# A change to a kernel

A Trainium2 kernel in raw Bass. Each change is traced through the code before it is run; then its result is given, and at the end why.

## The kernel

This version passes the check below. Parts that the changes do not touch are left out, as marked.

~~~python
import concourse.bass as bass
from concourse import mybir
from contextlib import ExitStack
def adaln_moe_two_layers(
    nc: bass.Bass,
    x: bass.AP,
    subj: bass.AP,
    lang: bass.AP,
    c0_w: bass.AP,
    c0_b: bass.AP,
    f0_router: bass.AP,
    f0_gate_up: bass.AP,
# ... lines 13 to 31 left out
    out: bass.AP,
):
# ... lines 34 to 39 stand in the diff
    ds = bass.ds
    P = 128
    T, H = x.shape
    B = subj.shape[1]
    S = T // B
    NSUB = c0_w.shape[0]
    E0, _, F0x2 = f0_gate_up.shape
    F0 = F0x2 // 2
    C0 = F0 // P
    NLANG = c1_b2.shape[0]
    A = c1_w1.shape[1] // NLANG
    E1, _, F1 = f1_w1.shape
    C1 = F1 // P
    TOP_K = 2
    CAP = min(max(4, -(-TOP_K * 5 * T // (4 * E1))), T)
# ... lines 55 to 58 left out
    NT = T // P
    G = 4
    NG = NT // G
    GB = G * P // S
    GP = G * P
    QB = P // S
    NBLK = NT + E0 - 1
    NBLKP = -(-NBLK // 4) * 4
    U = 2
    UP = U * P
    GPE = CAP // UP
    NQ = E1 * GPE
# ... lines 71 to 73 left out
    HID = NLANG * A
    NCH = -(-HID // P)
    TAIL = HID - (NCH - 1) * P
    LASTK = TAIL + NLANG
    KROWS = [P] * (NCH - 1) + [LASTK]
    assert CAP % UP == 0 and TAIL % 32 == 0 and NG % 2 == 0 and E1 % 2 == 0 and GPE % 2 == 1
    rows0 = nc.dram_tensor("rows0", (NBLKP * P, ROW), fp32).ap()
    back0 = nc.dram_tensor("back0", (T, H), fp32).ap()
    rows1 = nc.dram_tensor("rows1", (E1 * CAP, ROW), fp32).ap()
    back1 = nc.dram_tensor("back1", (TOP_K * T, H), fp32).ap()
    x_g = x.rearrange("(g i p) h -> g p i h", p=P, i=G)
    out_g = out.rearrange("(g i p) h -> g p i h", p=P, i=G)
    back0_g = back0.rearrange("(g i p) h -> g p i h", p=P, i=G)
# ... lines 87 to 90 left out
    with ctx:
        def sb(name, shape, dt=fp32):
            return ctx.enter_context(nc.sbuf_tensor(name, shape, dt))
        def sem(name):
            return ctx.enter_context(nc.semaphore(name))
        acc = sb("acc", [P, NT, H])
        featT = sb("featT", [P, T])
        disp = sb("disp", [P, NT, ROW])
        c0w = sb("c0w", [P, NSUB * H])
        w_gu = sb("w_gu", [P, E0 * F0x2])
        w_dn = sb("w_dn", [P, E0 * C0 * H])
        shg = sb("shg", [P, F0])
        shu = sb("shu", [P, F0])
        shd = sb("shd", [P, C0, H])
        rt0 = sb("rt0", [P, E0])
        rt1 = sb("rt1", [P, E1])
# ... lines 107 to 113 stand in the diff
        sw2 = sb("sw2", [P, C1, H])
# ... lines 115 to 125 stand in the diff
        GX = 4 * F1
        grp_x = [w_gu[:, GX + k * U * ROW:GX + (k + 1) * U * ROW].rearrange("p (u r) -> p u r", r=ROW)
                 for k in range(NX)]
# ... lines 129 to 134 stand in the diff
        blk_y = [sb(f"blk_y{s}", [P, H]) for s in range(4)]
        blk_i = [sb(f"blk_i{s}", [P, 1], i32) for s in range(4)]
# ... lines 137 to 143 left out
        ident = sb("ident", [P, P])
# ... lines 145 to 147 left out
        subjI = sb("subjI", [NSUB, B], i32)
        langI = sb("langI", [NLANG, B], i32)
# ... lines 150 to 157 stand in the diff
        c0bT = sb("c0bT", [P, B])
        gamT = sb("gamT", [P, B])
        betT = sb("betT", [P, B])
        RT = NT // 4
# ... lines 162 to 170 left out
        before = sb("before", [P, E1], bf16)
# ... lines 172 to 184 left out
        padF = sb("padF", [P, E0])
        endE = sb("endE", [P, E0])
        ones_f = sb("ones_f", [P, E0])
# ... lines 188 to 195 stand in the diff
        rstd = [sb(f"rstd{k}", [P, G]) for k in range(2)]
        nmr = [sb(f"nmr{k}", [P, G]) for k in range(2)]
        epsc = sb("epsc", [P, 1])
        PS = [ctx.enter_context(nc.psum_tensor(f"PS{i}", [P, 512], fp32)) for i in range(8)]
        x_ld = [sem(f"x_ld{g}") for g in range(NG)]
        ld_small = sem("ld_small")
        ld_c0w = sem("ld_c0w")
        ld_tab = sem("ld_tab")
# ... lines 204 to 206 left out
        ld_l1 = sem("ld_l1")
        zero0 = sem("zero0")
        zero1 = sem("zero1")
        poolk = sem("poolk")
        dch = sem("dch")
        dve_ready = sem("dve_ready")
        pe_tab = sem("pe_tab")
# ... lines 214 to 230 left out
        blocks0 = sem("blocks0")
# ... lines 232 to 249 left out
        e_ix = sem("e_ix")
        y0_ld = [sem(f"y0_ld{k}") for k in range(4)]
# ... lines 252 to 257 stand in the diff
        b_var = sem("b_var")
        b_std = sem("b_std")
# ... lines 260 to 278 left out
        s_dn = sem("s_dn")
        s_ac = sem("s_ac")
# ... lines 281 to 288 stand in the diff
        q_oc = sem("q_oc")
        q_ix = sem("q_ix")
# ... lines 291 to 296 left out
        mm = nc.tensor.matmul
        def at(ap, i):
            return ap[i] if isinstance(i, int) else ap[ds(i, 1)].squeeze(0)
        def tile(buf, i):
# ... lines 301 to 310 stand in the diff
            for g in range(1, NG):
                sp.dma_start(acc[:, g * G:(g + 1) * G, :], x_g[g]).then_inc(x_ld[g], 16)
# ... lines 313 to 319 stand in the diff
                             zrow[:, 0:zw]).then_inc(zero0, 16)
            sp.dma_start(w_gu[:, :].rearrange("p (e f) -> p e f", e=E0),
# ... lines 322 to 330 left out
            sp.wait_ge(dve_ready, 1)
            sp.dma_start(a_w1[:, 0:HID], c1_w1).then_inc(ld_l1, 16)
            for c in range(NCH - 1):
                sp.dma_start(a_w2[:, c, :], c1_w2[c * P:(c + 1) * P, :]).then_inc(ld_l1, 16)
                sp.dma_start(a_b1[:, c:c + 1], c1_b1[c * P:(c + 1) * P, :]).then_inc(ld_l1, 16)
            c = NCH - 1
            sp.dma_start(a_w2[0:TAIL, c, :], c1_w2[c * P:HID, :]).then_inc(ld_l1, 16)
            sp.dma_start(a_w2[TAIL:LASTK, c, :], c1_b2).then_inc(ld_l1, 16)
            sp.dma_start(a_b1[0:TAIL, c:c + 1], c1_b1[c * P:HID, :]).then_inc(ld_l1, 16)
            sp.dma_start(sw1[:, :], f1_sh_w1).then_inc(ld_l1, 16)
            sp.dma_start(sw2[:, :, :], f1_sh_w2.rearrange("(c p) h -> p c h", p=P)).then_inc(ld_l1, 16)
            sp.dma_start(sb1[:, :], f1_sh_b1).then_inc(ld_l1, 16)
            sp.dma_start(sb2[:, :], f1_sh_b2.partition_broadcast(P)).then_inc(ld_l1, 16)
            def load_block(j, s, first=False):
# ... lines 345 to 347 left out
                sp.dma_start(blk_x[s][:, :], at(rows0_b, j)).then_inc(bx_ld[s], 16)
# ... lines 349 to 351 left out
            with sp.Fori(0, NBLKP // 4 - 1) as it:
                for s in range(4):
                    load_block(it * 4 + (4 + s), s)
            for s in range(4):
                sp.wait_ge(by_st[s], 16 * (NBLKP // 4))
# ... lines 357 to 377 stand in the diff
            for m in range(NX):
                load_group(m, m, first=True)
# ... lines 380 to 389 stand in the diff
                sp.wait_ge(gy_st[k], 16 * U * (NQ // 2))
            for g in range(NG):
                for k in range(TOP_K):
                    sp.dma_start(back[k][g], back1_g[k, g]).then_inc(fy_ld[g], 16)
            for g in range(NG):
                sp.wait_ge(f_ac, g + 1)
                sp.dma_start(out_g[g], acc[:, g * G:(g + 1) * G, :]).then_inc(o_st, 16)
            sp.wait_ge(o_st, 16 * NG)
# ... lines 398 to 412 stand in the diff
            gp.memset(rst1[:, :].rearrange("p (e i) -> p e i", i=RT)[:, :, 0:1], 0.0).then_inc(poolk, 1)
            gp.iota(rowI[:, :], pattern=[[1, 1]], base=0, channel_multiplier=1).then_inc(poolk, 1)
            gp.iota(codes[:, :], pattern=[[-P, NT]], base=FAR, channel_multiplier=-1,
                    allow_small_or_imprecise_dtypes=True).then_inc(poolk, 1)
            gp.iota(revE[:, :], pattern=[[-1, E0]], base=E0, channel_multiplier=0,
                    allow_small_or_imprecise_dtypes=True).then_inc(poolk, 1)
            gp.iota(baseE[:, :], pattern=[[CAP, E1]], base=-DROP, channel_multiplier=0,
                    allow_small_or_imprecise_dtypes=True).then_inc(poolk, 1)
            gp.iota(jrow[:, :], pattern=[[P, NBLKP]], base=0, channel_multiplier=0,
# ... lines 422 to 428 stand in the diff
            pool.wait_ge(poolk, 19)
            gp.tensor_copy(disp[:, :, H:ROW], codes[:, :].unsqueeze(2)).then_inc(codes0, 1)
            pool.wait_ge(zero0, 16 * (NBLKP // 4))
# ... lines 432 to 440 left out
            with pool.Fori(0, NBLKP // 4) as it:
                for s in range(4):
                    pool.wait_ge(e_oc, it * 4 + (s + 1))
# ... lines 444 to 477 left out
        def _(eng):
            sc = nc.scalar
            def cp(dst, src):
                return sc.activation(dst, src, ACT.Copy)
# ... lines 482 to 505 left out
            for n in range(NG):
                for c in range(C0):
                    eng.wait_ge(pe_gu, 2 * C0 * n + 2 * c + 1)
                    if n >= 1:
                        eng.wait_ge(act_done, C0 * (n - 1) + c + 1)
# ... lines 511 to 515 left out
            def copy_xT(j, k):
                eng.wait_ge(e_xt, j + 1)
                cp(blk_xT[k][:, :], PS[5 + k][:, 0:P]).then_inc(e_xc, 1)
            def silu(j, k):
                eng.wait_ge(e_gu, j + 1)
                sc.activation(blk_s[k][:, :], PS[k][:, 0:F0], ACT.Silu).then_inc(e_sl, 1)
            def copy_aT(j, k):
                eng.wait_ge(e_ta, j + 1)
                cp(blk_aT[k][:, :], PS[2 + k][:, 0:F0]).then_inc(e_at, 1)
# ... lines 525 to 536 left out
            for j in range(NBLKP - 4, NBLKP):
                act_stage(j, j % 2, last=j == NBLKP - 1)
            copy_aT(NBLKP - 1, (NBLKP - 1) % 2)
# ... lines 540 to 546 stand in the diff
                   PS[6][:, :].rearrange("p (i h) -> p i h", h=H)).then_inc(b_tk, 1)
            def shared1_silu(n):
                for c in range(C1):
                    eng.wait_ge(s_gu, C1 * n + c + 1)
                    eng.wait_ge(b_w2, NG)
                    if n >= 2:
                        eng.wait_ge(s_dn, n - 1)
# ... lines 554 to 556 left out
            for n in range(NG + 2):
                if n + 1 < NG:
                    copy_x1(n + 1)
                if n < NG:
                    for c in range(NCH):
                        eng.wait_ge(b_w1, NCH * n + c + 1)
                        if n >= 2:
                            eng.wait_ge(b_w2, n - 1)
                        sc.activation(act[n % 2][0:KROWS[c], c, :], PS[1 + c][0:KROWS[c], :], ACT.Relu,
                                      bias=a_b1[0:KROWS[c], c:c + 1]).then_inc(b_rl, 1)
                if 1 <= n < NG + 1:
                    k = (n - 1) % 2
                    eng.wait_ge(b_var, n)
# ... lines 570 to 572 left out
                if 1 <= n < NG + 1:
                    eng.wait_ge(b_nb, n)
# ... lines 575 to 580 left out
            eng.wait_ge(ex_in, 1)
            sc.activation(t1[:, 0:NT * E1], t1[:, 0:NT * E1], ACT.Exp).then_inc(ex_out, 1)
            eng.preload_act_table(ACT.Silu)
            for n in range(1, NG):
# ... lines 585 to 608 stand in the diff
                    ins = sc.activation(back[1][g][:, i, :], back[1][g][:, i, :], ACT.Copy,
                                        scale=wk[:, 1, g * G + i:g * G + i + 1])
                ins.then_inc(f_sc, 1)
        @block.vector
        def _(dve):
            v = nc.vector
            chain = [0]
            def link(ins):
                chain[0] += 1
                ins.then_inc(dch, 1)
# ... lines 619 to 625 stand in the diff
            dve.wait_ge(poolk, 19)
            link(v.tensor_copy(rowF[:, :], rowI[:, :]))
            link(v.tensor_scalar(other[:, :], colL[:, :], rowF[0:NLANG, :], -BIG, ALU.not_equal, ALU.mult))
            dve.wait_ge(ld_tab, 16 * 7)
# ... lines 630 to 632 left out
            v.engine_nop().then_inc(dve_ready, 1)
            dve.wait_ge(pe_tab, 1)
# ... lines 635 to 650 left out
            for n in range(NG + 1):
                if n >= 1:
                    m = n - 1
                    dve.wait_ge(pe_ht, n)
                    v.tensor_tensor(featT[:, m * GP:n * GP].rearrange("p (b s) -> p b s", s=S),
                                    PS[5][:, :].rearrange("p (b s) -> p b s", s=S),
                                    bc(c0bT[:, m * GB:n * GB].unsqueeze(2), [P, GB, S]),
                                    ALU.add).then_inc(hT_done, 1)
# ... lines 659 to 663 left out
                if n >= 1:
                    dve.wait_ge(pe_l, n)
                    v.tensor_copy(lg[:, m * G * E0:n * G * E0], PS[6][:, 0:G * E0]).then_inc(lg_done, 1)
# ... lines 667 to 669 left out
            def glu0(n):
                for c in range(C0):
                    dve.wait_ge(sil_done, C0 * n + c + 1)
                    dve.wait_ge(pe_gu, 2 * C0 * n + 2 * c + 2)
                    if n >= 2:
                        dve.wait_ge(pe_dn, n - 1)
                    v.tensor_tensor(act[n % 2][:, c, :], PS[2 * c + 1][:, :], sil[:, c, :],
                                    ALU.mult).then_inc(act_done, 1)
            def add0(n):
                dve.wait_ge(pe_dn, n + 1)
                a = acc[:, n * G:(n + 1) * G, :]
                v.tensor_tensor(a, a, PS[4][:, :].rearrange("p (i h) -> p i h", h=H), ALU.add).then_inc(acc0, 1)
# ... lines 682 to 694 left out
            link(v.tensor_tensor(t3[:, :], t3[:, :], mask[:, :], ALU.mult))
            link(v.tensor_reduce(slotF[:, 0, :], by_t(t3[:, :], NT), AX.X, ALU.add))
            v.tensor_copy(slot[:, 0, :], slotF[:, 0, :]).then_inc(slots0, 1)
# ... lines 698 to 705 stand in the diff
                add0(n - 1)
            def index(j, s, turn, first=False):
                dve.wait_ge(bx_ld[s], turn * 16 + 16)
                if not first:
                    dve.wait_ge(by_st[s], turn * 16)
                v.tensor_scalar(blk_i[s][:, :], blk_x[s][:, H:ROW], -1.0, float(FAR), ALU.mult,
                                ALU.add).then_inc(e_ix, 1)
            def glu(j, k):
                dve.wait_ge(e_sl, j + 1)
                v.tensor_tensor(blk_a[k][:, :], PS[k][:, F0:F0x2], blk_s[k][:, :], ALU.mult).then_inc(e_ac, 1)
# ... lines 716 to 728 left out
            for j in range(NBLKP - 2, NBLKP):
                result(j, j % 4)
            dve.wait_ge(acc0, NG)
# ... lines 732 to 738 stand in the diff
                cols = slice(k * WE + i0 * E1, k * WE + (i0 + n) * E1)
                link(v.scalar_tensor_tensor(out=keep[:, cols], in0=pos, scalar=float(CAP), in1=mask[:, cols],
                                            op0=ALU.is_lt, op1=ALU.mult))
# ... lines 742 to 747 left out
                v.tensor_scalar(slot[:, k, i0:i0 + n], slotF[:, k, i0:i0 + n], float(DROP), None,
                                ALU.add).then_inc(slots1, 1)
            def first_choices(r):
                cols = slice(r * RT * E1, (r + 1) * RT * E1)
# ... lines 752 to 754 left out
            def first_slots(r):
# ... lines 756 to 758 left out
                    link(v.tensor_copy(before[:, :], last))
# ... lines 760 to 768 stand in the diff
                    first_slots((n - 3) * G // RT - 1)
                if 1 <= n < NG + 1:
# ... lines 771 to 773 left out
                    dve.wait_ge(x1_done, n)
# ... lines 775 to 784 left out
                if 2 <= n < NG + 2:
# ... lines 786 to 790 left out
                    v.tensor_tensor(f3, f3, bc(betT[:, g * GB:(g + 1) * GB].unsqueeze(2), [P, GB, S]),
                                    ALU.add).then_inc(b_xn, 1)
                if 1 <= n < NG + 1:
                    dve.wait_ge(b_std, n)
                    link(v.reciprocal(rstd[k][:, :], rstd[k][:, :]))
                    v.scalar_tensor_tensor(out=nmr[k][:, :], in0=mv[:, :, 0], scalar=-1.0, in1=rstd[k][:, :],
                                           op0=ALU.mult, op1=ALU.mult).then_inc(b_nb, 1)
# ... lines 798 to 811 left out
            v.tensor_tensor(te(t1[:, 0:WE], E1), te(lg[:, 0:WE], E1), bc(m1[:, :].unsqueeze(2), L3),
                            ALU.subtract).then_inc(ex_in, 1)
# ... lines 814 to 843 left out
            def q_index(k, turn):
# ... lines 845 to 870 stand in the diff
                    t = g * G + i
                    ins = v.scalar_tensor_tensor(out=acc[:, t, :], in0=back[0][g][:, i, :], scalar=wk[:, 0, t:t + 1],
                                                 in1=acc[:, t, :], op0=ALU.mult, op1=ALU.add)
                link(ins)
                dve.wait_ge(f_sc, g + 1)
                a = acc[:, g * G:(g + 1) * G, :]
                v.tensor_tensor(a, a, back[1][g], ALU.add).then_inc(f_ac, 1)
        @block.tensor
# ... lines 879 to 890 stand in the diff
                    pe.wait_ge(xT_done, n)
# ... lines 892 to 898 stand in the diff
                if n >= 1:
# ... lines 900 to 908 left out
                if n < NG:
# ... lines 910 to 912 left out
                    _, offs = nc.values_load_multi_w_load_instructions(
                        w0off[0:1, n * GB:(n + 1) * GB], engines=(mybir.EngineType.PE,), min_val=0,
                        max_val=(NSUB - 1) * H, skip_runtime_bounds_check_because="subjects are under NSUB")
# ... lines 916 to 957 left out
            mm(PS[5][:, :], ones_b[:, :], seen[:, :], start=False, stop=True).then_inc(pe_rank0, 1)
# ... lines 959 to 962 left out
            def x_tr(j, s, turn, k):
                pe.wait_ge(bx_ld[s], turn * 16 + 16)
                tr(PS[5 + k][:, 0:P], blk_x[s][:, 0:H]).then_inc(e_xt, 1)
            def gate_up(j, k, off):
                pe.wait_ge(e_xc, j + 1)
                mm(PS[k][:, :], blk_xT[k][:, :], w_gu[:, ds(off, F0x2)], start=True, stop=True).then_inc(e_gu, 1)
            def a_tr(j, k):
                pe.wait_ge(e_ac, j + 1)
                for c in range(C0):
                    last = tr(tile(PS[2 + k], c), tile(blk_a[k], c))
                last.then_inc(e_ta, 1)
            def down(j, k, off, first=False):
                pe.wait_ge(e_at, j + 1)
                if not first:
                    pe.wait_ge(e_oc, j - 1)
                for c in range(C0):
# ... lines 979 to 1029 stand in the diff
            WE = NT * E1
            def rank1(r):
                cols = slice(r * RT * E1, (r + 1) * RT * E1)
# ... lines 1033 to 1041 left out
            def shared1_up(n):
                for c in range(C1):
                    if n >= 1:
# ... lines 1045 to 1067 stand in the diff
                    rank1((n - 3) * G // RT - 1)
                if 1 <= n < NG + 1:
                    m = n - 1
                    pe.wait_ge(b_rl, NCH * n)
# ... lines 1072 to 1101 left out
            def shared1_down(n):
                pe.wait_ge(s_sl, C1 * (n + 1))
                if n >= 1:
                    pe.wait_ge(s_ac, n)
                for i in range(G):
                    for c in range(C1):
                        last = mm(tile(PS[4], i), tile(act[n % 2][:, c, :], i), sw2[:, c, :],
                                  start=c == 0, stop=c == C1 - 1)
                last.then_inc(s_dn, 1)
            shared1_down(0)
# ... lines 1112 to 1123 stand in the diff
            shared1_down(NG - 1)
            def q_tr(k, turn):
                pe.wait_ge(gx_ld[k], turn * 16 + 16)
                for u in range(U):
                    last = tr(tile(PS[0], u), grp_x[k][:, u, 0:H])
# ... lines 1129 to 1136 stand in the diff
                pe.wait_ge(q_sl, q * C1 + C1)
                if not first:
                    pe.wait_ge(q_oc, q - 1)
                for u in range(U):
                    for c in range(C1):
                        last = mm(PS[5 + k][:, u * P:(u + 1) * P], act[k][:, c, u * P:(u + 1) * P],
# ... lines 1143 to 1166 stand in the diff
def kernel(**inputs):
    import numpy as np
# ... lines 1169 to 1175 left out
    nl, _, na = lw1.shape
# ... lines 1177 to 1213 left out
~~~

## The check

Each version is built for the chip and then run in the instruction-level simulator with its race detector on. The run must end, and the outputs must be finite and agree with the reference within bounds. A version can fail by a data race, a semaphore race, a deadlock, NaN or inf, wrong values, a read of memory that it has not written, or a refusal by the build. The simulator fills memory that was never written with NaN and refuses most reads of bytes that still belong to an earlier tile. The race detector takes semaphore waits and drains, with what follows from them, as order. Queue order serves between TensorE's matmuls and transposes, except in the row-tile case below; on another engine it does not order a compute instruction's write after an earlier compute instruction's read, whatever the distance. It also counts as data races, when nothing orders them, two engines on one PSUM bank and 32-partition quadrant, reads included; two matmuls from different row tiles of one tiling mode into one bank and quadrant; and two Pool instructions in which different Q7 cores both read or both write the same 16 partitions, the cores being counted from each operand's start partition. A wait on an engine's compute instruction covers its earlier compute instructions. Most reads of SBUF or PSUM bytes last written under another tensor's name are refused, padding included.

## Change 1, to the kernel above

~~~diff
--- before.py
+++ after.py
@@ -34,6 +34,7 @@
     fp32 = mybir.dt.float32
     bf16 = mybir.dt.bfloat16
     i32 = mybir.dt.int32
+    fp32r = mybir.dt.float32r
     ALU = mybir.AluOpType
     ACT = mybir.ActivationFunctionType
     AX = mybir.AxisListType
@@ -107,7 +108,9 @@
         c0bs = sb("c0bs", [NSUB, H])
         gam = sb("gam", [NLANG, H])
         bet = sb("bet", [NLANG, H])
-        a_w1 = sb("a_w1", [P, (NCH - 1) * P + LASTK])
+        a_w1 = sb("a_w1", [P, NCH * P])
+        a_w1h = sb("a_w1h", [P, NCH * P], fp32r)
+        a_w1l = sb("a_w1l", [P, NCH * P], fp32r)
         a_w2 = sb("a_w2", [P, NCH, H])
         a_b1 = sb("a_b1", [P, NCH])
         sw1 = sb("sw1", [P, F1])
@@ -115,11 +118,13 @@
         sb1 = sb("sb1", [P, C1])
         sb2 = sb("sb2", [P, H])
         xT = [sb(f"xT{k}", [P, GP]) for k in range(2)]
+        xh = [sb(f"xh{k}", [P, GP], fp32r) for k in range(2)]
+        xl = [sb(f"xl{k}", [P, GP], fp32r) for k in range(2)]
         condS = sb("condS", [P, G, H])
         act = [sb(f"act{k}", [P, C1, GP]) for k in range(2)]
         sil = sb("sil", [P, C0, GP])
-        y0g = [sb(f"y0g{k}", [P, G, H]) for k in range(4)]
-        nrm = [sb(f"nrm{k}", [P, G, H]) for k in range(2)]
+        y0g = [w_dn[:, k * GP:(k + 1) * GP].rearrange("p (i h) -> p i h", h=H) for k in range(4)]
+        nrm = [c0w[:, k * GP:(k + 1) * GP].rearrange("p (i h) -> p i h", h=H) for k in range(2)]
         w1r = [w_gu[:, k * F1:(k + 1) * F1] for k in range(2)]
         w2r = [w_gu[:, (2 + k) * F1:(3 + k) * F1].rearrange("p (c h) -> p c h", c=C1) for k in range(2)]
         NX = GPE
@@ -129,6 +134,8 @@
         FX = GX + NX * U * ROW
         back = [[a[:, o + g * GP:o + (g + 1) * GP].rearrange("p (i h) -> p i h", h=H) for g in range(NG)]
                 for a, o in ((w_dn, 0), (w_gu, FX))]
+        w1h = [sb(f"w1h{k}", [P, F1], fp32r) for k in range(2)]
+        w1l = [sb(f"w1l{k}", [P, F1], fp32r) for k in range(2)]
         b1r = [sb(f"b1r{k}", [P, C1]) for k in range(2)]
         b2r = [sb(f"b2r{k}", [P, H]) for k in range(2)]
         blk_x = [sb(f"blk_x{s}", [P, ROW]) for s in range(4)]
@@ -150,8 +157,8 @@
         w0off = sb("w0off", [1, B], i32)
         rowI = sb("rowI", [P, 1], i32)
         rowF = sb("rowF", [P, 1])
-        colL = sb("colL", [NLANG, HID + NLANG])
-        other = sb("other", [NLANG, HID + NLANG], bf16)
+        colL = sb("colL", [NLANG, NCH * P])
+        other = sb("other", [NLANG, NCH * P], bf16)
         hot0 = sb("hot0", [NSUB, B])
         hot1 = sb("hot1", [NLANG, B])
         hot1b = sb("hot1b", [NLANG, B], bf16)
@@ -188,8 +195,7 @@
         jrow = sb("jrow", [1, NBLKP])
         cmpj = sb("cmpj", [1, NBLKP, E0 - 1])
         bexp = sb("bexp", [1, NBLKP])
-        guo = sb("guo", [1, NBLKP], i32)
-        dno = sb("dno", [1, NBLKP], i32)
+        w_at = sb("w_at", [1, NBLKP + 2, 2], i32)
         cnt1 = sb("cnt1", [P, E1])
         bn6 = sb("bn6", [P, G, 6])
         mv = sb("mv", [P, G, 2])
@@ -252,6 +258,8 @@
         x1_done = sem("x1_done")
         b_xt = sem("b_xt")
         b_xc = sem("b_xc")
+        b_xl = sem("b_xl")
+        b_ws = sem("b_ws")
         b_w1 = sem("b_w1")
         b_rl = sem("b_rl")
         b_w2 = sem("b_w2")
@@ -281,8 +289,11 @@
         gx_ld = [sem(f"gx_ld{k}") for k in range(NX)]
         gy_st = [sem(f"gy_st{k}") for k in range(2)]
         w_ld = [sem(f"w_ld{k}") for k in range(2)]
+        wb_ld = [sem(f"wb_ld{k}") for k in range(2)]
         q_xt = sem("q_xt")
         q_xc = sem("q_xc")
+        q_xl = sem("q_xl")
+        w_sp = sem("w_sp")
         q_gu = sem("q_gu")
         q_sl = sem("q_sl")
         q_dn = sem("q_dn")
@@ -301,10 +312,10 @@
             return buf[:, i * P:(i + 1) * P]
         @block.sync
         def _(sp):
+            sp.dma_start(acc[:, 0:G, :], x_g[0]).then_inc(x_ld[0], 16)
             sp.dma_start(w0off[:, :], subj).then_inc(ld_small, 16)
             sp.dma_start(subjI[:, :], subj.partition_broadcast(NSUB)).then_inc(ld_tab, 16)
             sp.dma_start(langI[:, :], lang.partition_broadcast(NLANG)).then_inc(ld_tab, 16)
-            sp.dma_start(acc[:, 0:G, :], x_g[0]).then_inc(x_ld[0], 16)
             for dst, src in ((c0bs[:, :], c0_b), (gam[:, :], c1_gamma), (bet[:, :], c1_beta),
                              (rt0[:, :], f0_router), (rt1[:, :], f1_router)):
                 sp.dma_start(dst, src).then_inc(ld_tab, 16)
@@ -313,7 +324,7 @@
             sp.dma_start(shg[:, :], f0_sh_gate).then_inc(ld_sh0, 16)
             sp.dma_start(shu[:, :], f0_sh_up).then_inc(ld_sh0, 16)
             sp.dma_start(shd[:, :, :], f0_sh_down.rearrange("(c p) h -> p c h", p=P)).then_inc(ld_sh0, 16)
-            sp.wait_ge(poolk, 1)
+            sp.wait_ge(poolk, 3)
             zw = ROW * 4
             for r in range(0, NBLKP * P, P * 4):
                 sp.dma_start(rows0[r:r + P * 4, :].rearrange("(p a) r -> p (a r)", p=P),
@@ -357,21 +368,25 @@
             for g in range(NG):
                 if g >= 4:
                     sp.wait_ge(x1_done, g - 3)
-                sp.dma_start(y0g[g % 4][:, :, :], back0_g[g]).then_inc(y0_ld[g % 4], 16)
-            def load_weights(e, k, free_at=None):
+                sp.dma_start(y0g[g % 4], back0_g[g]).then_inc(y0_ld[g % 4], 16)
+            def load_weights(e, k, split=None):
+                if split is not None:
+                    sp.wait_ge(w_sp, split)
+                sp.dma_start(w1r[k], at(f1_w1, e)).then_inc(w_ld[k], 16)
+            def load_rest(e, k, free_at=None):
                 if free_at is not None:
                     sp.wait_ge(q_oc, free_at)
-                sp.dma_start(w1r[k], at(f1_w1, e)).then_inc(w_ld[k], 16)
-                sp.dma_start(w2r[k], at(f1_w2, e).rearrange("(c p) h -> p c h", p=P)).then_inc(w_ld[k], 16)
-                sp.dma_start(b1r[k][:, :], at(f1_b1, e)).then_inc(w_ld[k], 16)
-                sp.dma_start(b2r[k][:, :], f1_b2[ds(e, 1), :].partition_broadcast(P)).then_inc(w_ld[k], 16)
+                sp.dma_start(w2r[k], at(f1_w2, e).rearrange("(c p) h -> p c h", p=P)).then_inc(wb_ld[k], 16)
+                sp.dma_start(b1r[k][:, :], at(f1_b1, e)).then_inc(wb_ld[k], 16)
+                sp.dma_start(b2r[k][:, :], f1_b2[ds(e, 1), :].partition_broadcast(P)).then_inc(wb_ld[k], 16)
             def load_group(m, k, first=False):
                 if not first:
                     sp.wait_ge(q_xt, m - (NX - 1))
                     sp.wait_ge(q_ix, m - (NX - 1))
                 sp.dma_start(grp_x[k], at(rows1_q, m)).then_inc(gx_ld[k], 16)
-            load_weights(0, 0)
-            load_weights(1, 1)
+            for e in range(2):
+                load_weights(e, e)
+                load_rest(e, e)
             for k in range(TOP_K):
                 for h in range(2):
                     sp.wait_ge(sc1[k][h], 16 * (NT // 2))
@@ -380,10 +395,13 @@
             with sp.Fori(0, E1 // 2 - 1) as it:
                 for u in range(2 * GPE):
                     load_group(it * (2 * GPE) + (NX + u), u % NX)
+                    if u == 0:
+                        load_weights(it * 2 + 2, 0, it * 4 + 2)
                     if u == GPE:
-                        load_weights(it * 2 + 2, 0, it * (2 * GPE) + GPE)
+                        load_rest(it * 2 + 2, 0, it * (2 * GPE) + GPE)
+                        load_weights(it * 2 + 3, 1, it * 4 + 4)
                     if u == 2 * GPE - 1:
-                        load_weights(it * 2 + 3, 1, it * (2 * GPE) + 2 * GPE)
+                        load_rest(it * 2 + 3, 1, it * (2 * GPE) + 2 * GPE)
             for m in range(NX + (E1 // 2 - 1) * 2 * GPE, NQ):
                 load_group(m, m % NX)
             for k in range(2):
@@ -398,15 +416,16 @@
         @block.gpsimd
         def _(pool):
             gp = nc.gpsimd
+            gp.memset(ident[:, :], 0.0).then_inc(poolk, 1)
+            pool.wait_ge(poolk, 1)
+            gp.affine_select(out=ident[:, :], in_=ident[:, :], compare_op=ALU.not_equal, fill=1.0,
+                             base=0, pattern=[[-1, P]], channel_multiplier=1).then_inc(poolk, 1)
             gp.memset(zrow[:, :], 0.0).then_inc(poolk, 1)
-            gp.memset(ident[:, :], 0.0).then_inc(poolk, 1)
             gp.memset(tri[:, :], -1.0).then_inc(poolk, 1)
             gp.memset(ones_b[:, :], 1.0).then_inc(poolk, 1)
             gp.memset(rst[:, :], 1.0).then_inc(poolk, 1)
             gp.memset(rst1[:, :], 1.0).then_inc(poolk, 1)
-            pool.wait_ge(poolk, 6)
-            gp.affine_select(out=ident[:, :], in_=ident[:, :], compare_op=ALU.not_equal, fill=1.0,
-                             base=0, pattern=[[-1, P]], channel_multiplier=1).then_inc(poolk, 1)
+            pool.wait_ge(poolk, 7)
             gp.affine_select(out=tri[:, :], in_=tri[:, :], compare_op=ALU.is_ge, fill=0.0,
                              base=0, pattern=[[-1, P]], channel_multiplier=1).then_inc(poolk, 1)
             gp.memset(rst[:, :].rearrange("p (e i) -> p e i", i=NT)[:, :, 0:1], 0.0).then_inc(poolk, 1)
@@ -422,7 +441,7 @@
                     allow_small_or_imprecise_dtypes=True).then_inc(poolk, 1)
             gp.iota(colL[:, 0:HID], pattern=[[1, NLANG], [0, A]], base=0, channel_multiplier=0,
                     allow_small_or_imprecise_dtypes=True).then_inc(poolk, 1)
-            gp.iota(colL[:, HID:HID + NLANG], pattern=[[1, NLANG]], base=0, channel_multiplier=0,
+            gp.iota(colL[:, HID:NCH * P], pattern=[[1, NCH * P - HID]], base=0, channel_multiplier=0,
                     allow_small_or_imprecise_dtypes=True).then_inc(poolk, 1)
             gp.memset(ones_f[:, :], 1.0).then_inc(poolk, 1)
             gp.memset(epsc[:, :], LN_EPS).then_inc(poolk, 1)
@@ -540,7 +559,7 @@
             eng.wait_ge(ld_l1, 16 * (2 * (NCH - 1) + 8))
             def copy_x1(n):
                 eng.wait_ge(b_xt, n + 1)
-                cp(xT[n % 2][:, :], PS[0][:, :]).then_inc(b_xc, 1)
+                cp(xh[n % 2][:, :], PS[0][:, :]).then_inc(b_xc, 1)
             def copy_rows(m):
                 eng.wait_ge(b_bt, m + 1)
                 cp(disp[:, m * G:(m + 1) * G, 0:H],
@@ -585,24 +604,27 @@
                 shared1_silu(n)
             def q_copy(q, q_slot):
                 eng.wait_ge(q_xt, q + 1)
-                cp(xT[q_slot][:, 0:UP], PS[0][:, 0:UP]).then_inc(q_xc, 1)
-            def q_silu(q, k, e):
+                cp(xh[q_slot][:, 0:UP], PS[0][:, 0:UP]).then_inc(q_xc, 1)
+            def q_silu(q, k, e, biases=None):
+                if biases is not None:
+                    eng.wait_ge(wb_ld[e], biases)
                 for c in range(C1):
                     if c % 2 == 0:
                         eng.wait_ge(q_gu, q * (C1 // 2) + (c // 2 + 1))
                     sc.activation(act[k][:, c, 0:UP], PS[1 + k * (C1 // 2) + c // 2][:, (c % 2) * UP:(c % 2 + 1) * UP],
                                   ACT.Silu, bias=b1r[e][:, c:c + 1]).then_inc(q_sl, 1)
-            def q_stage(q, k, e, last=False):
+            def q_stage(q, b, it48=0, last=False):
                 if not last:
-                    q_copy(q + 1, 1 - k)
-                q_silu(q, k, e)
+                    q_copy(q + 1, (b + 1) % 2)
+                q_silu(q, b % 2, b // GPE % 2,
+                       it48 + (b // (2 * GPE) + 1) * 48 if b % GPE == 0 else None)
             q_copy(0, 0)
-            q_stage(0, 0, 0)
+            q_stage(0, 0)
             with eng.Fori(0, E1 // 2 - 1) as it:
                 for u in range(2 * GPE):
-                    q_stage(it * (2 * GPE) + (1 + u), (1 + u) % 2, (1 + u) // GPE % 2)
+                    q_stage(it * (2 * GPE) + (1 + u), 1 + u, it * 48)
             for q in range(1 + (E1 // 2 - 1) * 2 * GPE, NQ):
-                q_stage(q, q % 2, q // GPE % 2, last=q == NQ - 1)
+                q_stage(q, q, last=q == NQ - 1)
             for g in range(NG):
                 eng.wait_ge(fy_ld[g], 16 * TOP_K)
                 for i in range(G):
@@ -619,7 +641,8 @@
                 dve.wait_ge(dch, chain[0])
             def bc(ap, shape):
                 return ap.to_broadcast(shape)
-            v.memset(a_w1[:, HID:(NCH - 1) * P + LASTK], 0.0)
+            v.memset(a_w1[:, HID:NCH * P], 0.0)
+            link(v.memset(w_at[:, :, :], 0))
             v.memset(a_b1[TAIL:LASTK, NCH - 1:NCH], 1.0).then_inc(dve_ready, 1)
             dve.wait_ge(ld_small, 16)
             link(v.tensor_scalar(w0off[:, :], w0off[:, :], float(H), None, ALU.mult))
@@ -698,8 +721,8 @@
             link(v.tensor_tensor(cmpj[:, :, :], bc(jrow[:, :].unsqueeze(2), [1, NBLKP, E0 - 1]),
                                  bc(endE[0:1, 0:E0 - 1].unsqueeze(1), [1, NBLKP, E0 - 1]), ALU.is_ge))
             link(v.tensor_reduce(bexp[:, :], cmpj[:, :, :], AX.X, ALU.add))
-            v.tensor_scalar(guo[:, :], bexp[:, :], float(F0x2), None, ALU.mult)
-            v.tensor_scalar(dno[:, :], bexp[:, :], float(C0 * H), None, ALU.mult).then_inc(blocks0, 1)
+            v.tensor_scalar(w_at[:, 0:NBLKP, 0], bexp[:, :], float(F0x2), None, ALU.mult)
+            v.tensor_scalar(w_at[:, 2:NBLKP + 2, 1], bexp[:, :], float(C0 * H), None, ALU.mult).then_inc(blocks0, 1)
             for n in range(1, NG + 1):
                 if n < NG:
                     glu0(n)
@@ -732,7 +755,7 @@
             def residual(n):
                 dve.wait_ge(y0_ld[n % 4], 16 * (n // 4 + 1))
                 a = acc[:, n * G:(n + 1) * G, :]
-                v.tensor_tensor(a, a, y0g[n % 4][:, :, :], ALU.add).then_inc(x1_done, 1)
+                v.tensor_tensor(a, a, y0g[n % 4], ALU.add).then_inc(x1_done, 1)
             WE = NT * E1
             L3 = [P, NT, E1]
             def choice_slots(k, i0, n, pos):
@@ -760,9 +783,21 @@
                 else:
                     link(v.tensor_tensor(before[:, :], before[:, :], last, ALU.add))
                 choice_slots(0, r * RT, RT, PS[7][:, WE:WE + RT * E1])
+            def x1_low(n):
+                dve.wait_ge(b_xc, n + 1)
+                if n >= 2:
+                    dve.wait_ge(b_w1, NCH * (n - 1))
+                v.tensor_tensor(xl[n % 2][:, :], PS[0][:, :], xh[n % 2][:, :].bitcast(fp32),
+                                ALU.subtract).then_inc(b_xl, 1)
+            dve.wait_ge(ld_l1, 16 * (2 * (NCH - 1) + 8))
+            link(v.tensor_copy(a_w1h[:, :], a_w1[:, :]))
+            v.tensor_tensor(a_w1l[:, :], a_w1[:, :], a_w1h[:, :].bitcast(fp32), ALU.subtract).then_inc(b_ws, 1)
             residual(0)
+            x1_low(0)
             residual(1)
             for n in range(NG + 3):
+                if n + 1 < NG:
+                    x1_low(n + 1)
                 if n + 2 < NG:
                     residual(n + 2)
                 if (n - 3) * G % RT == 0 and n > 3:
@@ -845,26 +880,42 @@
                 dve.wait_ge(gx_ld[k], turn * 16 + 16)
                 v.tensor_scalar(grp_i[k][:, :], grp_x[k][:, :, H], -1.0, float(FAR), ALU.mult,
                                 ALU.add).then_inc(q_ix, 1)
+            def q_low(q, k):
+                dve.wait_ge(q_xc, q + 1)
+                v.tensor_tensor(xl[k][:, 0:UP], PS[0][:, 0:UP], xh[k][:, 0:UP].bitcast(fp32),
+                                ALU.subtract).then_inc(q_xl, 1)
+            def split_weights(k, loaded, e2):
+                dve.wait_ge(w_ld[k], loaded)
+                v.tensor_copy(w1h[k][:, :], w1r[k]).then_inc(w_sp, 1)
+                dve.wait_ge(w_sp, e2 + 1)
+                v.tensor_tensor(w1l[k][:, :], w1r[k], w1h[k][:, :].bitcast(fp32), ALU.subtract).then_inc(w_sp, 1)
             def q_result(q, k, e, turn=None):
                 dve.wait_ge(q_dn, q + 1)
                 if turn is not None:
                     dve.wait_ge(gy_st[k], turn * (16 * U))
                 v.tensor_tensor(grp_y[k][:, :, :], PS[5 + k][:, 0:UP].rearrange("p (u h) -> p u h", h=H),
                                 bc(b2r[e][:, :].unsqueeze(1), [P, U, H]), ALU.add).then_inc(q_oc, 1)
+            def q_stage(q, b, it2=0, itg=0, it4=0, it16=0):
+                if not (isinstance(q, int) and q + 2 >= NQ):
+                    q_index((b + 2) % NX, it2 + (b + 2) // NX)
+                    q_low(q + 2, b % 2)
+                q_result(q, b % 2, b // GPE % 2, itg + b // 2 if b >= 2 else None)
+                if b % (2 * GPE) == 1:
+                    split_weights(1, it16 + 16 * (b // (2 * GPE) + 1), it4 + (b // (2 * GPE) * 4 + 2))
+                if b % (2 * GPE) == GPE + 1 and not (isinstance(q, int) and q + GPE >= NQ):
+                    split_weights(0, it16 + 16 * (b // (2 * GPE) + 2), it4 + (b // (2 * GPE) * 4 + 4))
+            split_weights(0, 16, 0)
             q_index(0, 0)
             q_index(1, 0)
+            q_low(0, 0)
+            q_low(1, 1)
             for q in range(2):
-                q_index(q + 2, 0)
-                q_result(q, q, 0)
+                q_stage(q, q)
             with dve.Fori(0, E1 // 2 - 1) as it:
                 for u in range(2 * GPE):
-                    b = 2 + u
-                    q_index((b + 2) % NX, it * 2 + (b + 2) // NX)
-                    q_result(it * (2 * GPE) + b, b % 2, b // GPE % 2, it * GPE + b // 2)
+                    q_stage(it * (2 * GPE) + (2 + u), 2 + u, it * 2, it * GPE, it * 4, it * 16)
             for q in range(2 + (E1 // 2 - 1) * 2 * GPE, NQ):
-                if q + 2 < NQ:
-                    q_index((q + 2) % NX, (q + 2) // NX)
-                q_result(q, q % 2, q // GPE % 2, q // 2)
+                q_stage(q, q)
             for g in range(NG):
                 dve.wait_ge(fy_ld[g], 16 * TOP_K)
                 for i in range(G):
@@ -879,12 +930,6 @@
         def _(pe):
             def tr(dst, src, k=P):
                 return nc.tensor.transpose(dst, src, ident[0:k, 0:k])
-            pe.wait_ge(dve_ready, 2)
-            pe.wait_ge(ld_tab, 16 * 7)
-            pe.wait_ge(poolk, 19)
-            mm(PS[6][:, 0:B], c0bs[:, :], hot0[:, :], start=True, stop=True)
-            mm(PS[6][:, B:2 * B], gam[:, :], hot1[:, :], start=True, stop=True)
-            mm(PS[6][:, 2 * B:3 * B], bet[:, :], hot1[:, :], start=True, stop=True).then_inc(pe_tab, 1)
             def x_in(n):
                 pe.wait_ge(x_ld[n], 16)
                 if n >= 1:
@@ -892,7 +937,14 @@
                 for i in range(G):
                     last = tr(tile(PS[0], i), acc[:, n * G + i, :])
                 last.then_inc(pe_xt, 1)
+            pe.wait_ge(poolk, 2)
             x_in(0)
+            pe.wait_ge(dve_ready, 2)
+            pe.wait_ge(ld_tab, 16 * 7)
+            pe.wait_ge(poolk, 19)
+            mm(PS[6][:, 0:B], c0bs[:, :], hot0[:, :], start=True, stop=True)
+            mm(PS[6][:, B:2 * B], gam[:, :], hot1[:, :], start=True, stop=True)
+            mm(PS[6][:, 2 * B:3 * B], bet[:, :], hot1[:, :], start=True, stop=True).then_inc(pe_tab, 1)
             for n in range(NG + 1):
                 if n + 1 < NG:
                     x_in(n + 1)
@@ -979,51 +1031,46 @@
                     last = mm(PS[4 if k == 0 else 7][:, 0:H], blk_aT[k][:, c * P:(c + 1) * P],
                               w_dn[:, ds(off + c * H, H)], start=c == 0, stop=c == C0 - 1)
                 last.then_inc(e_dn, 1)
-            def offsets(tab, at, n, most):
+            def offsets(j, n):
                 _, vals = nc.values_load_multi_w_load_instructions(
-                    tab[0:1, ds(at, n)], engines=(mybir.EngineType.PE,), min_val=0, max_val=most,
+                    w_at[0:1, ds(j, n), :].rearrange("o j k -> o (j k)"), engines=(mybir.EngineType.PE,), min_val=0,
+                    max_val=(E0 - 1) * max(F0x2, C0 * H),
                     skip_runtime_bounds_check_because="a count of at most E0 - 1, times the stride")
-                return vals
-            GU_MAX = (E0 - 1) * F0x2
-            DN_MAX = (E0 - 1) * C0 * H
+                return vals[0::2], [nc.s_assert_within(
+                    v, 0, (E0 - 1) * C0 * H, skip_runtime_bounds_check_because="the down weights' stride")
+                    for v in vals[1::2]]
             pe.wait_ge(acc0, NG)
             pe.wait_ge(blocks0, 1)
             pe.wait_ge(slots0, 1)
             pe.wait_ge(tok_done, NG)
             pe.wait_ge(ld_gu, 16)
             pe.wait_ge(ld_dn, 16)
-            def pe_stages(j0, turn, s_off, stages, offs_g, offs_d, lo=None):
-                for i in range(stages):
-                    s = i % 4
+            def pe_stages(j0, turn, offs_g, offs_d):
+                for i in range(len(offs_g)):
                     j = j0 + i
                     static = isinstance(j, int)
                     if not (static and j == NBLKP - 1):
-                        x_tr(j + 1, (s + 1) % 4, turn + (1 if s == 3 else 0), (s + 1) % 2)
-                    gate_up(j, s % 2, offs_g[i])
+                        x_tr(j + 1, (i + 1) % 4, turn + (i + 1) // 4, (i + 1) % 2)
+                    gate_up(j, i % 2, offs_g[i])
                     if not (static and j < 2):
-                        down(j - 2, s % 2, offs_d[i], first=static and j < 4)
+                        down(j - 2, i % 2, offs_d[i], first=static and j < 4)
                     if not (static and j < 1):
-                        a_tr(j - 1, (s + 1) % 2)
+                        a_tr(j - 1, (i + 1) % 2)
             x_tr(0, 0, 0, 0)
-            og = offsets(guo, 0, 4, GU_MAX)
-            od = offsets(dno, 0, 2, DN_MAX)
-            pe_stages(0, 0, 0, 4, og, [None, None] + list(od))
-            with pe.Fori(0, NBLKP // 4 - 2) as it:
-                og = offsets(guo, it * 4 + 4, 4, GU_MAX)
-                od = offsets(dno, it * 4 + 2, 4, DN_MAX)
-                pe_stages(it * 4 + 4, it + 1, 0, 4, og, od)
-            og = offsets(guo, NBLKP - 4, 4, GU_MAX)
-            od = offsets(dno, NBLKP - 6, 6, DN_MAX)
-            pe_stages(NBLKP - 4, NBLKP // 4 - 1, 0, 4, og, od)
-            down(NBLKP - 2, 0, od[4])
+            pe_stages(0, 0, *offsets(0, 4))
+            with pe.Fori(0, (NBLKP - 8) // 8) as it:
+                pe_stages(it * 8 + 4, it * 2 + 1, *offsets(it * 8 + 4, 8))
+            pe_stages(NBLKP - 4, NBLKP // 4 - 1, *offsets(NBLKP - 4, 4))
+            _, od = offsets(NBLKP, 2)
+            down(NBLKP - 2, 0, od[0])
             a_tr(NBLKP - 1, 1)
-            down(NBLKP - 1, 1, od[5])
+            down(NBLKP - 1, 1, od[1])
             pe.wait_ge(e_oc, NBLKP)
             pe.wait_ge(ld_l1, 16 * (2 * (NCH - 1) + 8))
             def x1_in(n):
                 pe.wait_ge(x1_done, n + 1)
                 if n >= 1:
-                    pe.wait_ge(b_xc, n)
+                    pe.wait_ge(b_xl, n)
                 for i in range(G):
                     last = tr(tile(PS[0], i), acc[:, n * G + i, :])
                 last.then_inc(b_xt, 1)
@@ -1045,23 +1092,26 @@
                         pe.wait_ge(s_sl, C1 * (n - 1) + c + 1)
                     mm(PS[c][:, :], sw1[:, c * P:(c + 1) * P], featT[:, n * GP:(n + 1) * GP],
                        start=True, stop=True).then_inc(s_gu, 1)
+            pe.wait_ge(b_ws, 1)
             x1_in(0)
             for n in range(NG + 3):
                 if n == NG + 1:
-                    pe.wait_ge(b_xc, NG)
+                    pe.wait_ge(b_xl, NG)
                     pe.wait_ge(b_rl, NCH * NG)
                     pe.wait_ge(b_var, NG)
                     shared1_up(0)
                 if n + 1 < NG:
                     x1_in(n + 1)
                 if n < NG:
-                    pe.wait_ge(b_xc, n + 1)
+                    pe.wait_ge(b_xl, n + 1)
                     if n >= 1:
                         pe.wait_ge(b_rl, NCH * n)
                     for c in range(NCH):
-                        cols = slice(c * P, c * P + KROWS[c])
-                        mm(PS[1 + c][0:KROWS[c], :], a_w1[:, cols], xT[n % 2][:, :], start=True, stop=False)
-                        mm(PS[1 + c][0:KROWS[c], :].rearrange("p (b s) -> p b s", s=S), other[:, cols],
+                        cols = slice(c * P, (c + 1) * P)
+                        mm(PS[1 + c][:, :], a_w1h[:, cols], xh[n % 2][:, :], start=True, stop=False)
+                        mm(PS[1 + c][:, :], a_w1h[:, cols], xl[n % 2][:, :], start=False, stop=False)
+                        mm(PS[1 + c][:, :], a_w1l[:, cols], xh[n % 2][:, :], start=False, stop=False)
+                        mm(PS[1 + c][:, :].rearrange("p (b s) -> p b s", s=S), other[:, cols],
                            hot1b[:, n * GB:(n + 1) * GB].unsqueeze(2).to_broadcast([NLANG, GB, S]),
                            start=False, stop=True).then_inc(b_w1, 1)
                 if (n - 3) * G % RT == 0 and n > 3:
@@ -1112,12 +1162,12 @@
             rank1(NT // RT - 1)
             shared1_up(1)
             shared1_up(2)
-            shared1_down(1)
             pe.wait_ge(b_tk, NG)
             pe.wait_ge(mk1, NT // RT + 1)
             mm(PS[6][:, 0:E1], ones_b[:, :], before[:, :], start=True, stop=True)
             mm(PS[5][:, 0:WE], tri[:, :], mask[:, WE:2 * WE], start=True, stop=False)
             mm(PS[5][:, 0:WE], ones_b[:, :], seen[:, WE:2 * WE], start=False, stop=True).then_inc(pe_rank1, 1)
+            shared1_down(1)
             for n in range(3, NG):
                 shared1_up(n)
                 shared1_down(n - 1)
@@ -1129,8 +1179,11 @@
                 last.then_inc(q_xt, 1)
             def q_up(q, k, e):
                 for c in range(C1):
-                    last = mm(PS[1 + k * (C1 // 2) + c // 2][:, (c % 2) * UP:(c % 2 + 1) * UP],
-                              w1r[e][:, c * P:(c + 1) * P], xT[k][:, 0:UP], start=True, stop=True)
+                    y = PS[1 + k * (C1 // 2) + c // 2][:, (c % 2) * UP:(c % 2 + 1) * UP]
+                    high, low = (w[e][:, c * P:(c + 1) * P] for w in (w1h, w1l))
+                    mm(y, high, xh[k][:, 0:UP], start=True, stop=False)
+                    mm(y, high, xl[k][:, 0:UP], start=False, stop=False)
+                    last = mm(y, low, xh[k][:, 0:UP], start=False, stop=True)
                     if c % 2 == 1:
                         last.then_inc(q_gu, 1)
             def q_down(q, k, e, first=False):
@@ -1143,24 +1196,24 @@
                                   w2r[e][:, c, :], start=c == 0, stop=c == C1 - 1)
                 last.then_inc(q_dn, 1)
             def q_stage(q, w, e, we, k, turn, weights=None, first=False, last=False):
-                pe.wait_ge(q_xc, q + 1)
+                pe.wait_ge(q_xl, q + 1)
                 if not last:
                     q_tr(k, turn)
                 if weights is not None:
-                    pe.wait_ge(w_ld[e], weights)
+                    pe.wait_ge(w_sp, weights)
                 q_up(q, w, e)
                 if not (isinstance(q, int) and q == 0):
                     q_down(q - 1, 1 - w, we, first=first)
-            def q_args(b, it2=0, it64=0):
+            def q_args(b, it2=0, it4=0):
                 return (b % 2, b // GPE % 2, (b - 1) // GPE % 2, (b + 1) % NX, it2 + (b + 1) // NX,
-                        (it64 + (b // (2 * GPE) + 1) * 64) if b % GPE == 0 else None)
+                        it4 + 2 * (b // GPE + 1) if b % GPE == 0 else None)
             pe.wait_ge(s_ac, NG)
             q_tr(0, 0)
             for q in range(3):
                 q_stage(q, *q_args(q), first=True)
             with pe.Fori(0, E1 // 2 - 1) as it:
                 for u in range(2 * GPE):
-                    q_stage(it * (2 * GPE) + (3 + u), *q_args(3 + u, it * 2, it * 64))
+                    q_stage(it * (2 * GPE) + (3 + u), *q_args(3 + u, it * 2, it * 4))
             for q in range(3 + (E1 // 2 - 1) * 2 * GPE, NQ):
                 q_stage(q, *q_args(q), last=q == NQ - 1)
             q_down(NQ - 1, (NQ - 1) % 2, (E1 - 1) % 2)
~~~

### Trace

**Step 1. Hunks in order.**
- New dtype name `fp32r`.
- `a_w1` widens to NCH*P. New `a_w1h`, `a_w1l`, `xh`, `xl`, `w1h`, `w1l`.
- `y0g` becomes views of `w_dn`, and `nrm` becomes views of `c0w`.
- `colL` and `other` widen. `guo` and `dno` merge into `w_at`.
- New semaphores `b_xl`, `b_ws`, `wb_ld`, `q_xl`, `w_sp`.
- SP: the first x load moves up, the zrow wait becomes 3, and weight loads split into `load_weights` and `load_rest`.
- Pool: `ident` is built first, and the `colL` iota is longer.
- ACT: copies go to `xh`, and silu waits on `wb_ld`.
- DVE: `w_at`, `x1_low`, `q_low`, `split_weights`, `q_stage`.
- PE: `x_in(0)` runs before the tables, offsets pass through `w_at`, block loop of 8, three-term matmuls, `shared1_down(1)` moved.

**Step 2. Pool count.** The order is ident 1, select 2, zrow 3, tri 4, ones_b 5, rst 6, rst1 7. `pool.wait_ge(poolk, 7)` then covers tri and both rst memsets. The tri select makes 8, where the count stood before, and the total stays 19. SP's wait of 3 covers zrow. PE's wait of 2 covers the finished `ident` that `x_in(0)` reads, and `x_ld[0]` covers `acc`. The table matmuls after it wait only on DVE, SP and Pool, none of which needs PE by then. No cycle shows.

**Step 3. Padding columns.** Are HID to NCH*P written before being read? DVE memsets them in `a_w1`; the next `link` waits on `dch`, covering the memset, and the DMA writes only 0:HID. The new iota fills `colL[:, HID:NCH*P]` with 0,1,2..., so language row l still matches column HID+l. The surplus columns give -BIG in PSUM rows that the Relu, cut to KROWS[c], never reads. `a_w1h` waits for all of `ld_l1`: 1 + 2(NCH-1) + 7 loads equals the constant. `a_w1l` follows a link, and PE waits `b_ws`.

**Step 4. `y0g` over `w_dn`.** Can PE's `down` still be reading when SP loads? SP waits `by_st[s] >= 16 * (NBLKP // 4)` for all four slots. Those stores follow `e_oc`, which follows `e_dn`, so every down matmul is over. `back[0]` reuses the bytes only after the `gy_st` waits, later than every residual. The name is `w_dn` throughout. For `nrm`, the PE reads of `c0w` precede `pe_ht` and DVE's later work, and ACT's normalisation waits `b_nb`. The width needs NSUB*H >= 1024; NSUB is not printed.

**Step 5. `w_at`.** Column 0 of entry j is gate-up for j; column 1 of entry j is down for j-2. `down(j - 2, ..., offs_d[i])` therefore matches. The last call reads entries NBLKP and NBLKP+1, whose column 0 is the memset zero and whose column 1 holds blocks NBLKP-2 and NBLKP-1. The memset is linked early; `blocks0` on the second write covers the first.

**Step 6. Block loop.** With it=0, j0=4, turn=1: i=0 transposes block 5, slot 1, turn 1; i=3 gives block 8, slot 0, turn 2; i=7 gives block 12, slot 0, turn 3. Each equals block//4. `Fori(0, (NBLKP - 8) // 8)` needs NBLKP to be a multiple of 8. Sizes can be inferred: `back[1]` ends at 4*F1 + NX*U*ROW + T in `w_gu`. With F1=512, T=4096, E1=8, CAP=1280 and GPE=5, that is 2048+1290+4096=7434 columns, so E0=16 with F0x2=512 fits (8192). Then NBLK=47, NBLKP=48, and 40/8=5 exactly. T=2048 with E0=16 gives 32, and 24/8=3. The shapes are not printed, so this is likely rather than proved. Sixteen register values per trip is a heavier load on PE; the Trainium skill does not say the register count.

**Step 7. Layer-one split.** PS[0] is read by ACT (`b_xc`), then by DVE after `b_xc`, and PE refills after `b_xl >= n`. The two readers never overlap, which "PSUM — Partial Sum Buffer" demands for one bank and quadrant. `xh[n%2]` rewrite: ACT waits `b_xt` n+1, and `x1_in(n)` on PE follows the matmuls of n-2 and the wait for `x1_low(n-1)`. `xl[n%2]` rewrite waits `b_w1 >= NCH*(n-1)`, the matmuls of n-2. DVE at trip n waits for copy n+1, which needs `x1_done` n+2, given by residual(n+1) at trip n-1. ACT's and PE's trips n-1 need printed DVE work up to trip n-1. Left-out PE lines could add more.

**Step 8. `shared1_down(1)` moved.** PE now waits `mk1` before it. If DVE waited for `s_dn` 2 before its last `mk1`, both would stop. Lines 814-843 are left out, so nothing can be built on that. ACT's silu(2) needs only s_dn 1, which down(0) gives. `shared1_up(2)` needs silu(1), also unblocked.

**Step 9. Expert counts, GPE=5, NQ=40.** `w_sp` runs: start 2; b=1 waits 3, ends 4; b=6 (e2=4) ends 6; b=11 (e2=6) ends 8; next trip b=6 uses 8, b=11 uses 10. Experts 6 and 7 end at 14 and 16; q=36 is skipped since 41 >= 40. PE asks 2 at q=0, 4 at q=5, 6 at q=10, 8 at q=15, 16 at q=35, all right. `w_ld[0]` asks 16, 32, 48, 64; SP reloads `w1r[0]` after w_sp 2, 6, 10, each after that slot's subtraction.

**Step 10. Overwriting `w1h[0]`.** At b=6 DVE has passed `q_dn >= 7`, from `q_down(6)` in PE stage 7, after `q_up(4)`. At b=11 `q_up(9)` is past. PE no longer waits for `w2r` itself: `q_down` waits `q_sl`, and silu waited `wb_ld[e]` for 48 at q=0 and 5, 96 at q=10, 192 at q=35, which are three loads per turn. The reload waits q_oc 5 or 10, after the last use.

**Step 11. Progress.** DVE `q_low(2)` before `q_result(0)` needs ACT copy 2, which needs silu(0) and PE stage 1; neither needs result 0. At q=10, PE needs w_sp 6, fed by SP's u=0 load. SP's u=9 wait for q_oc 10 needs stage 10, whose group 11 came at u=6. No cycle.

**Step 12. PSUM and operands.** `q_up` writes two column halves of one bank as consecutive closed groups, so the second `start=True` clears bits nobody still accumulates on. Reuse of banks 1..4 follows silu(q-2) through copy q and `q_low(q)`. Each subtraction has one PSUM input. Float32r outputs come from ACT or DVE writes, and the full 128 output columns suit that mode. SBUF growth is about 8 KiB net; the total cannot be formed.

**Step 13. Weighing.** No printed line leads to a failure. The riskiest new access is the `w1h`/`w1l` overwrite under PE reads, closed by `dve.wait_ge(q_dn, q + 1)` ahead of `split_weights`. Residual doubt lies in the moved `shared1_down(1)` against unseen DVE lines, and in registers and space. The forecast is a pass.

Verdict before the run: it passes the check (chance of passing: 79 in 100).

### Result

The version passed the check.

## Why change 1 passed

A near version failed with a data race:

~~~text
RaceCondition: Single-core race (core 0)
READ(w1h0) without proper synchronization with prior op WRITE(w1h0) which is DVE instruction #545, but this READ is only synchronized with DVE instructions through #540.
Prior Instruction I-2552 : DVE TensorCopy wait:S[w_ld0]>=R[DVE_tmp_2549] out=[dt.float32r@w1h0_set:[[512, 128], [1, 512]]] in=[dt.float32@w_gu_set:[[8192, 128], [1, 512]]]  update:S[dch]++1
Current Instruction I-2554 : DVE TensorTensor wait:S[dch]>=155 out=[dt.float32r@w1l0_set:[[512, 128], [1, 512]]] in=[dt.float32@w_gu_set:[[8192, 128], [1, 512]], dt.float32@w1h0_set:[[512, 128], [1, 512]]] op=AluOpType.subtract  update:S[w_sp]++1
~~~

From that version to this one:

~~~diff
--- before.py
+++ after.py
@@ -397,8 +397,8 @@
                     load_group(it * (2 * GPE) + (NX + u), u % NX)
                     if u == 0:
-                        load_weights(it * 2 + 2, 0, it * 2 + 1)
+                        load_weights(it * 2 + 2, 0, it * 4 + 2)
                     if u == GPE:
                         load_rest(it * 2 + 2, 0, it * (2 * GPE) + GPE)
-                        load_weights(it * 2 + 3, 1, it * 2 + 2)
+                        load_weights(it * 2 + 3, 1, it * 4 + 4)
                     if u == 2 * GPE - 1:
                         load_rest(it * 2 + 3, 1, it * (2 * GPE) + 2 * GPE)
@@ -885,7 +885,8 @@
                 v.tensor_tensor(xl[k][:, 0:UP], PS[0][:, 0:UP], xh[k][:, 0:UP].bitcast(fp32),
                                 ALU.subtract).then_inc(q_xl, 1)
-            def split_weights(k, loaded):
+            def split_weights(k, loaded, e2):
                 dve.wait_ge(w_ld[k], loaded)
-                link(v.tensor_copy(w1h[k][:, :], w1r[k]))
+                v.tensor_copy(w1h[k][:, :], w1r[k]).then_inc(w_sp, 1)
+                dve.wait_ge(w_sp, e2 + 1)
                 v.tensor_tensor(w1l[k][:, :], w1r[k], w1h[k][:, :].bitcast(fp32), ALU.subtract).then_inc(w_sp, 1)
             def q_result(q, k, e, turn=None):
@@ -895,5 +896,5 @@
                 v.tensor_tensor(grp_y[k][:, :, :], PS[5 + k][:, 0:UP].rearrange("p (u h) -> p u h", h=H),
                                 bc(b2r[e][:, :].unsqueeze(1), [P, U, H]), ALU.add).then_inc(q_oc, 1)
-            def q_stage(q, b, it1=0, it2=0, itg=0):
+            def q_stage(q, b, it2=0, itg=0, it4=0, it16=0):
                 if not (isinstance(q, int) and q + 2 >= NQ):
                     q_index((b + 2) % NX, it2 + (b + 2) // NX)
@@ -901,8 +902,8 @@
                 q_result(q, b % 2, b // GPE % 2, itg + b // 2 if b >= 2 else None)
                 if b % (2 * GPE) == 1:
-                    split_weights(1, 16 * (it1 + b // (2 * GPE) + 1))
+                    split_weights(1, it16 + 16 * (b // (2 * GPE) + 1), it4 + (b // (2 * GPE) * 4 + 2))
                 if b % (2 * GPE) == GPE + 1 and not (isinstance(q, int) and q + GPE >= NQ):
-                    split_weights(0, 16 * (it1 + b // (2 * GPE) + 2))
-            split_weights(0, 16)
+                    split_weights(0, it16 + 16 * (b // (2 * GPE) + 2), it4 + (b // (2 * GPE) * 4 + 4))
+            split_weights(0, 16, 0)
             q_index(0, 0)
             q_index(1, 0)
@@ -913,5 +914,5 @@
             with dve.Fori(0, E1 // 2 - 1) as it:
                 for u in range(2 * GPE):
-                    q_stage(it * (2 * GPE) + (2 + u), 2 + u, it, it * 2, it * GPE)
+                    q_stage(it * (2 * GPE) + (2 + u), 2 + u, it * 2, it * GPE, it * 4, it * 16)
             for q in range(2 + (E1 // 2 - 1) * 2 * GPE, NQ):
                 q_stage(q, q)
@@ -1204,7 +1205,7 @@
                 if not (isinstance(q, int) and q == 0):
                     q_down(q - 1, 1 - w, we, first=first)
-            def q_args(b, it2=0):
+            def q_args(b, it2=0, it4=0):
                 return (b % 2, b // GPE % 2, (b - 1) // GPE % 2, (b + 1) % NX, it2 + (b + 1) // NX,
-                        it2 + (b // GPE + 1) if b % GPE == 0 else None)
+                        it4 + 2 * (b // GPE + 1) if b % GPE == 0 else None)
             pe.wait_ge(s_ac, NG)
             q_tr(0, 0)
@@ -1213,5 +1214,5 @@
             with pe.Fori(0, E1 // 2 - 1) as it:
                 for u in range(2 * GPE):
-                    q_stage(it * (2 * GPE) + (3 + u), *q_args(3 + u, it * 2))
+                    q_stage(it * (2 * GPE) + (3 + u), *q_args(3 + u, it * 2, it * 4))
             for q in range(3 + (E1 // 2 - 1) * 2 * GPE, NQ):
                 q_stage(q, *q_args(q), last=q == NQ - 1)
~~~

The easiest place to break is `split_weights`: DVE writes `w1h[k]` and then reads it back to form `w1l[k]`. This version counts the copy on `w_sp` and waits `dve.wait_ge(w_sp, e2 + 1)`. The target moves with the trip: for slot 0 at b=6 it is 5, 9, 13; for slot 1 at b=11 it is 7, 11, 15.

The near version wrapped the copy in `link(...)`. That helper waits for the Python count `chain[0]`, which is fixed when the code is emitted, while `dch` keeps rising on every `Fori` trip. The message prints exactly this: the copy updates `S[dch]++1`, the subtraction has `wait:S[dch]>=155`, and the read is ordered only through DVE #540, not the write, #545. The failing pass is likely the second trip, where 155 was already met. That the trip is the second is not run separately.

Counting both instructions on `w_sp` doubles its steps, so the SP and PE targets became `it * 4 + 2`, `it * 4 + 4` and `it4 + 2 * (b // GPE + 1)`.

The deciding rule, that DVE queue order does not cover write-then-read, comes from the message. The Trainium skill's VectorE page agrees for the chip: its DRAIN does not make a same-engine read-after-write safe.

The trace in hindsight. The forecast was right. One clause is false: step 12's "Each subtraction has one PSUM input" holds for `x1_low` and `q_low`, but the subtractions that form `a_w1l` and `w1l` read SBUF alone; the limit of one PSUM input is kept either way. Step 9 decided it: it recounted `w_sp` as 2, 4, 6, 8, up to 16, with "b=1 waits 3", which is the copy-to-subtract wait. It did not say why a trip-dependent wait is needed, and step 13 named the PE overwrite as the riskiest access instead. Steps 6 (E0, T), 8 (`mk1`) and 12 (space, the float32r mode) rested on inference or left-out lines. The pass settles the doubts on `shared1_down(1)`, registers and space for this check. The message's 8192 and 512 match step 6's widths of `w_gu` and F1.

To carry over. When a DVE write and a dependent DVE read are placed in a `Fori` body, check that the wait between them has a target that grows with the trip. A helper that waits for a Python counter gives a fixed target, which later trips meet at once.
